# A change to a kernel

A Trainium2 kernel in Tile for eight cores. Each change is traced through the code before it is run; then its result is given, and at the end why.

## The inputs

From the reference program:

~~~python
kernel_name = 'mk_xattn_ffn_d1_seqx_r8_f20e63'
~~~

The reference program's inputs, by name, type and shape, before any split over the cores:

~~~text
x: bfloat16 [16, 128, 256]
fside_S2_0: bfloat16 [128]
ctx_2048: bfloat16 [16, 128, 256]
L0_xattn_k: bfloat16 [16, 256]
L0_ffn_w_gate: bfloat16 [256, 8]
L0_ffn_w1: bfloat16 [8, 256, 512]
L0_ffn_w3: bfloat16 [8, 256, 512]
L0_ffn_w2: bfloat16 [8, 512, 256]
~~~

## The kernel

This version passes the check below.

~~~python
import numpy as np
import ml_dtypes
from concourse import mybir
import concourse.bass as bass
from concourse.libnrt import PhysicalAddress, logical_to_physical_core_id
from concourse.kernels.custom_comms.operand import get_peer_info
F32 = mybir.dt.float32
BF = mybir.dt.bfloat16
ALU = mybir.AluOpType
AF = mybir.ActivationFunctionType
CORES = ("core_a", "core_b", "hbm")
EPS = 1e-5
C = 64
def input_shard_spec():
    return {
        "x": (None, CORES, None),
        "ctx_2048": (None, CORES, None),
        "fside_S2_0": (CORES,),
        "L0_xattn_k": (CORES, None),
    }
def phys_of(arm, q):
    lg = arm.logical - arm.logical % 8 + q
    return PhysicalAddress.from_phys(logical_to_physical_core_id(lg, arm.node_id_4), node_id=arm.node_id_4)
def const_table():
    t = np.zeros((128, 128 * 4 + 64 + 8), np.float32)
    p = np.arange(128)[:, None]
    m = np.arange(128)[None, :]
    t[:, 0:128] = p == m
    t[:, 128:256] = p + m == 127
    t[:, 256:384] = (p % 16) == (m % 16)
    t[:, 384:512] = p <= m
    t[:, 512:576] = np.arange(1, 65)[None, :]
    t[:, 576:584] = -2e-7 * np.arange(8)[None, :]
    return t.astype(ml_dtypes.bfloat16)
def kernel(tc, ins, outs):
    nc = tc.nc
    x, ctx, kk, bias = ins["x"], ins["ctx_2048"], ins["L0_xattn_k"], ins["fside_S2_0"]
    wg, w1, w3, w2 = ins["L0_ffn_w_gate"], ins["L0_ffn_w1"], ins["L0_ffn_w3"], ins["L0_ffn_w2"]
    out = outs[0]
    V = nc.vector
    ctab = nc.inline_tensor(const_table())
    zero = nc.inline_tensor(np.zeros((2, 128), ml_dtypes.bfloat16))
    with (
        tc.sbuf_pool(name="const", bufs=1) as cp,
        tc.sbuf_pool(name="work", bufs=2) as wp,
        tc.tile_pool(name="dr", bufs=1, space=bass.MemoryType.DRAM) as dp,
        tc.psum_pool(name="pbig", bufs=4) as pbig,
        tc.psum_pool(name="pt", bufs=2) as pt,
        tc.psum_pool(name="pacc", bufs=1) as pacc,
    ):
        pad = dp.tile([2, 384], BF, name="pad")
        ct = cp.tile([128, 584], BF, name="ct")
        sk = cp.tile([128, 2], BF, name="sk")
        wgs = cp.tile([128, 2, 8], BF, name="wgs")
        xs = [cp.tile([128, 256], BF, name="xs%d" % h) for h in range(2)]
        cs = [cp.tile([128, 256], BF, name="cs%d" % h) for h in range(2)]
        def rows(t, h):
            return t[:, h * 8:(h + 1) * 8, :].rearrange("b i l -> i b l")
        nc.scalar.dma_start(out=pad[:, 128:384], in_=kk[:, :])
        nc.sync.dma_start(out=xs[0][:], in_=rows(x, 0))
        nc.gpsimd.dma_start(out=pad[:, 0:128], in_=zero[:, :])
        nc.sync.dma_start(out=xs[1][:], in_=rows(x, 1))
        nc.gpsimd.dma_start(out=ct[:, 0:256], in_=ctab[:, 0:256])
        nc.sync.dma_start(out=cs[0][:], in_=rows(ctx, 0))
        nc.sync.dma_start(out=cs[1][:], in_=rows(ctx, 1))
        nc.gpsimd.dma_start(out=wgs[:], in_=wg[:, :].rearrange("(k p) e -> p k e", p=128))
        nc.gpsimd.dma_start(out=ct[:, 256:584], in_=ctab[:, 256:584])
        for h in range(2):
            nc.gpsimd.dma_start(out=sk[:, h:h + 1], in_=bias[h * 8:h * 8 + 8].unsqueeze(1).unsqueeze(2).to_broadcast([8, 16, 1]))
        warm = cp.tile([128, 512], BF, name="warm")
        V.memset(warm[:].bitcast(mybir.dt.uint32), 0)
        epsb = cp.tile([128, 1], F32, name="epsb")
        V.memset(epsb[:], EPS)
        ones = cp.tile([128, 128], BF, name="ones")
        V.memset(ones[:], 1.0 / 256)
        rcv = [cp.tile([128, 8, 256], BF, name="rcv%d" % h) for h in range(2)]
        V.memset(rcv[0][:].bitcast(mybir.dt.uint32), 0)
        V.memset(rcv[1][:, 0:4, :].bitcast(mybir.dt.uint32), 0)
        nc.gpsimd.memset(rcv[1][:, 4:8, :].bitcast(mybir.dt.uint32), 0)
        with tc.collective(replica_groups=[list(range(8))], shared_outs=[rcv[0][:], rcv[1][:]], sems=2) as cc, tc.manual_schedule():
            body(tc, nc, cp, wp, dp, pbig, pt, pacc, rcv, cc, ctab, pad, ct, sk, wgs, xs, cs, warm, epsb, ones,
                 w1, w3, w2, out)
def body(tc, nc, cp, wp, dp, pbig, pt, pacc, rcv, cc, ctab, pad, ct, sk, wgs, xs, cs, warm, epsb, ones, w1, w3, w2, out):
    V, S, T, G, D = nc.vector, nc.scalar, nc.tensor, nc.gpsimd, nc.sync
    gt = [cp.tile([128, 256], BF, name="gt%d" % h) for h in range(2)]
    gn = [cp.tile([128, 256], BF, name="gn%d" % h) for h in range(2)]
    w1s = [cp.tile([128, 2, 2, 512], BF, name="w1s%d" % q) for q in range(4)]
    w3s = [cp.tile([128, 2, 2, 512], BF, name="w3s%d" % q) for q in range(4)]
    w2s = [cp.tile([128, 2, 4, 256], BF, name="w2s%d" % q) for q in range(4)]
    def load_w(q):
        D.dma_start(out=w1s[q][:], in_=w1[2 * q:2 * q + 2].rearrange("e (k p) i -> p e k i", p=128))
        D.dma_start(out=w3s[q][:], in_=w3[2 * q:2 * q + 2].rearrange("e (k p) i -> p e k i", p=128))
        D.dma_start(out=w2s[q][:], in_=w2[2 * q:2 * q + 2].rearrange("e (k p) i -> p e k i", p=128))
    for h in range(2):
        p0 = pad[:]
        D.dma_start(out=gt[h][:], in_=bass.AP(p0.tensor, p0.offset + h * 384 + 1, [[1, 128], [1, 256]]))
    for q in range(4):
        load_w(q)
    S.preload_act_table_set("natural_log_exp_and_others")
    ident = ct[:, 0:128]
    flipm = ct[:, 128:256]
    bmask = ct[:, 256:384]
    tri = ct[:, 384:512]
    iota1 = ct[:, 512:576]
    tie = ct[:, 576:584]
    skf = cp.tile([128, 2], F32, name="skf")
    mh = [cp.tile([128, 128], BF, name="mh%d" % h) for h in range(2)]
    acc = [pacc.tile([128, 512], F32, name="acc%d" % h) for h in range(2)]
    res = [cp.tile([128, 256], F32, name="res%d" % h) for h in range(2)]
    xn = [cp.tile([128, 256], BF, name="xn%d" % h) for h in range(2)]
    P = [[cp.tile([128, 2, C], BF, name="P%d%d" % (h, q)) for q in range(4)] for h in range(2)]
    PTs = [cp.tile([128, 4, 128], BF, name="PTs%d" % h) for h in range(2)]
    wgh = cp.tile([128, 2, 2, 8], BF, name="wgh")
    z = [dict(), dict()]
    def warmup(n, w=512):
        wt = pbig.tile([128, 512], F32, name="wt", tag="big")
        for i in range(n):
            T.matmul(wt[:, 0:w], warm[:, 0:128], warm[:, 0:w], start=True, stop=True)
    def ln_stats(h):
        st = wp.tile([128, 6], F32, name="st")
        mv = wp.tile([128, 2], F32, name="mv")
        rs = wp.tile([128, 1], F32, name="rs")
        V.bn_stats(st[:], xs[h][:])
        V.bn_aggr(mv[:], st[:])
        S.activation(rs[:], mv[:, 1:2], AF.Ln, bias=epsb[:])
        S.activation(rs[:], rs[:], AF.Exp, scale=-0.5)
        z[h].update(mv=mv, rs=rs)
    def ln_apply(h):
        v = cp.tile([128, 256], BF, name="v%d" % h)
        V.tensor_scalar(out=v[:], in0=xs[h][:], scalar1=z[h]["mv"][:, 0:1], scalar2=z[h]["rs"][:, 0:1], op0=ALU.subtract, op1=ALU.mult)
        z[h]["v"] = v
    def trans(h, src, name, evac):
        tp = pt.tile([128, 2, 128], BF, name="tp", tag="t")
        for s in range(2):
            T.transpose(tp[:, s, :], src[:, s * 128:(s + 1) * 128], ident)
        o = cp.tile([128, 2, 128], BF, name="%s%d" % (name, h))
        evac(o[:], tp[:])
        z[h][name] = o
    def toeplitz(h, evac):
        gp = pt.tile([128, 256], F32, name="gp", tag="t")
        T.matmul(gp[:], flipm, gt[h][:], start=True, stop=True)
        evac(gn[h][:], gp[:])
    def gate_prep():
        gm = acc[1][:, 256:264]
        for s in range(2):
            T.matmul(gm, ones[:], wgs[:, s, :], start=s == 0, stop=s == 1)
        wf = wp.tile([128, 2, 8], F32, name="wf")
        V.tensor_tensor(out=wf[:], in0=wgs[:], in1=gm.unsqueeze(1).to_broadcast([128, 2, 8]), op=ALU.subtract)
        V.tensor_scalar(out=wf[:], in0=wf[:], scalar1=1.0 / 30.0, scalar2=None, op0=ALU.mult)
        G.tensor_copy(wgh[:, 0], wf[:])
        G.tensor_tensor(out=wgh[:, 1], in0=wf[:], in1=wgh[:, 0], op=ALU.subtract)
    def kvm(h, s, E=V):
        kv = cp.tile([128, 8, 8, 16], BF, name="kv%d%d" % (h, s))
        E.tensor_tensor(
            out=kv[:],
            in0=z[h]["vT"][:, s, :].rearrange("p (i b) -> p i b", i=8).unsqueeze(2).to_broadcast([128, 8, 8, 16]),
            in1=z[h]["cT"][:, s, :].rearrange("p (j b) -> p j b", j=8).unsqueeze(1).to_broadcast([128, 8, 8, 16]),
            op=ALU.mult)
        z[h]["kv%d" % s] = kv
    def vxm(h):
        vx = wp.tile([128, 256], BF, name="vx")
        G.tensor_tensor(out=vx[:], in0=z[h]["v"][:], in1=cs[h][:], op=ALU.mult)
        z[h]["vx"] = vx
    def upm(h):
        up = pt.tile([128, 256], F32, name="up", tag="t")
        T.matmul(up[:], mh[h][:], z[h]["vx"][:], start=True, stop=True)
        z[h]["up"] = up
    def pum(h):
        pu = wp.tile([128, 256], BF, name="pu")
        V.tensor_tensor(out=pu[:], in0=z[h]["up"][:], in1=cs[h][:], op=ALU.mult)
        z[h]["pu"] = pu
    def resid(h):
        T.matmul(acc[h][:, 0:256], ident, xs[h][:], start=True, stop=False)
    def skipsum(h):
        T.matmul(acc[h][:, 0:256], ident, z[h]["pu"][:], start=False, stop=True)
    def conv(h, s, c):
        y = pbig.tile([128, 4, 8, 16], F32, name="y", tag="big")
        def sl(t):
            return z[h]["kv%d" % t][:, 4 * c:4 * c + 4].rearrange("p i j b -> p (i j b)")
        yo = y[:].rearrange("p i j b -> p (i j b)")
        if s == 0:
            T.matmul(yo, gn[h][:, 0:128], sl(0), start=True, stop=True)
        else:
            T.matmul(yo, gn[h][:, 128:256], sl(0), start=True, stop=False)
            T.matmul(yo, gn[h][:, 0:128], sl(1), start=False, stop=True)
        z[h]["y%d%d" % (s, c)] = y
    def ycopy(h, s, c):
        yb = wp.tile([128, 4, 8, 16], BF, name="yb", bufs=4)
        S.copy(yb[:], z[h]["y%d%d" % (s, c)][:])
        z[h]["y%d%d" % (s, c)] = yb
    def prod(h, s, c):
        src = z[h]["y%d%d" % (s, c)]
        pr = wp.tile([128, 4, 8, 16], BF, name="pr", bufs=4)
        V.tensor_tensor(
            out=pr[:], in0=src[:],
            in1=z[h]["cT"][:, s, c * 64:(c + 1) * 64].rearrange("p (i b) -> p i b", i=4).unsqueeze(2).to_broadcast([128, 4, 8, 16]),
            op=ALU.mult)
        z[h]["pr%d%d" % (s, c)] = pr
    def isum(h, s, c):
        pr = z[h]["pr%d%d" % (s, c)]
        for i in range(4):
            T.matmul(acc[h][:, s * 128:(s + 1) * 128], pr[:, i].rearrange("p j b -> p (j b)"), ident, start=False, stop=False)
    def r_sb(h):
        sb = wp.tile([128, 256], BF, name="sb")
        S.copy(sb[:], acc[h][:, 0:256])
        z[h]["sb"] = sb
    def r_res(h):
        S.copy(res[h][:], acc[h][:, 0:256])
    def r_stats(h):
        sb = z[h]["sb"]
        st = wp.tile([128, 6], F32, name="st2")
        mv = wp.tile([128, 2], F32, name="mv2")
        V.bn_stats(st[:], sb[:])
        z[h].update(mv2=mv, st2=st)
    def r_aggr(h):
        V.bn_aggr(z[h]["mv2"][:], z[h]["st2"][:])
    def r_trans(h, evac=S.copy):
        trans(h, z[h]["sb"], "sT", evac)
    def r_logits(h):
        lg = acc[h][:, 256:264]
        for s in range(2):
            for u in range(2):
                T.matmul(lg, z[h]["sT"][:, s, :], wgh[:, u, s, :], start=s == 0 and u == 0, stop=s == 1 and u == 1)
        z[h]["lg"] = lg
    def r_pick(h, fill=()):
        fill = list(fill)
        def gap():
            if fill:
                fill.pop(0)()
        mv, lg = z[h]["mv2"], z[h]["lg"]
        I32 = mybir.dt.int32
        ve, nv, y0, a1, y1, a2, y2 = [wp.tile([128, 1], F32, name="nw%d" % i) for i in range(7)]
        nr, m8 = [wp.tile([128, 8], F32, name="rt%d" % i) for i in range(2)]
        mask = wp.tile([128, 8], BF, name="mask")
        V.tensor_scalar(out=ve[:], in0=mv[:, 1:2], scalar1=EPS, scalar2=None, op0=ALU.add)
        V.tensor_scalar(out=nv[:], in0=mv[:, 1:2], scalar1=EPS, scalar2=-0.5, op0=ALU.add, op1=ALU.mult)
        V.tensor_scalar(out=y0[:].bitcast(I32), in0=ve[:].bitcast(I32), scalar1=-0.5, scalar2=float(0x5F3759DF), op0=ALU.mult, op1=ALU.add)
        V.scalar_tensor_tensor(out=a1[:], in0=y0[:], scalar=nv[:, 0:1], in1=y0[:], op0=ALU.mult, op1=ALU.mult)
        V.scalar_tensor_tensor(out=nr[:], in0=lg, scalar=y0[:, 0:1], in1=tie, op0=ALU.mult, op1=ALU.add)
        V.scalar_tensor_tensor(out=y1[:], in0=a1[:], scalar=1.5008909, in1=y0[:], op0=ALU.add, op1=ALU.mult)
        gap()
        V.max(m8[:], nr[:])
        V.scalar_tensor_tensor(out=a2[:], in0=y1[:], scalar=nv[:, 0:1], in1=y1[:], op0=ALU.mult, op1=ALU.mult)
        V.tensor_scalar(out=mask[:], in0=nr[:], scalar1=m8[:, 1:2], scalar2=None, op0=ALU.is_ge)
        gap()
        V.scalar_tensor_tensor(out=y2[:], in0=a2[:], scalar=1.5000006, in1=y1[:], op0=ALU.add, op1=ALU.mult)
        gap()
        z[h].update(mask=mask, rs2=y2)
    def r_xn(h):
        V.tensor_scalar(out=xn[h][:], in0=z[h]["sb"][:], scalar1=z[h]["mv2"][:, 0:1], scalar2=z[h]["rs2"][:, 0:1], op0=ALU.subtract, op1=ALU.mult)
    def r_cum(h):
        cum = acc[h][:, 264:272]
        T.matmul(cum, tri, z[h]["mask"][:], start=True, stop=True)
        z[h]["cum"] = cum
    def r_key(h):
        key = wp.tile([128, 8], BF, name="key")
        V.tensor_tensor(out=key[:], in0=z[h]["cum"], in1=z[h]["mask"][:], op=ALU.mult)
        z[h]["key"] = key
    def r_tanh(h):
        t = wp.tile([128, 8], F32, name="rt2")
        S.activation(t[:], z[h]["lg"], AF.Tanh, scale=z[h]["rs2"][:, 0:1])
        z[h]["t"] = t
    def r_P(h, q, E=V):
        E.tensor_tensor(
            out=P[h][q][:],
            in0=iota1.unsqueeze(1).to_broadcast([128, 2, C]),
            in1=z[h]["key"][:, 2 * q:2 * q + 2].unsqueeze(2).to_broadcast([128, 2, C]),
            op=ALU.is_equal)
    def r_w0(h):
        t = z[h]["t"]
        tm, d = [wp.tile([128, 8], F32, name="rw%d" % i) for i in range(2)]
        V.max(tm[:], t[:])
        G.tensor_scalar(out=d[:], in0=t[:], scalar1=tm[:, 0:1], scalar2=None, op0=ALU.subtract)
        z[h]["d"] = d
    def r_w1(h):
        th, den = [wp.tile([128, 8], F32, name="rv%d" % i) for i in range(2)]
        S.activation(th[:], z[h]["d"][:], AF.Tanh, scale=15.0)
        G.tensor_scalar(out=den[:], in0=th[:], scalar1=-1.0, scalar2=1.0, op0=ALU.mult, op1=ALU.add)
        z[h].update(th=th, den=den)
    def r_w2(h):
        th, den = z[h]["th"], z[h]["den"]
        ed = wp.tile([128, 8], F32, name="ed")
        ssum = wp.tile([128, 1], F32, name="ssum")
        z[h].update(ed=ed, ssum=ssum)
        return [
            lambda: V.reciprocal(den[:], den[:]),
            lambda: V.scalar_tensor_tensor(out=ed[:], in0=th[:], scalar=1.0, in1=den[:], op0=ALU.add, op1=ALU.mult, accum_out=ssum[:]),
            lambda: V.reciprocal(ssum[:], ssum[:]),
        ]
    def r_w3(h):
        ed, ssum = z[h]["ed"], z[h]["ssum"]
        w = wp.tile([128, 8], BF, name="w")
        G.tensor_scalar(out=w[:], in0=ed[:], scalar1=ssum[:, 0:1], scalar2=None, op0=ALU.mult)
        PW = [wp.tile([128, 2, C], BF, name="PW%d" % q) for q in range(4)]
        for q in range(4):
            G.tensor_tensor(out=PW[q][:], in0=P[h][q][:], in1=w[:, 2 * q:2 * q + 2].unsqueeze(2).to_broadcast([128, 2, C]), op=ALU.mult)
        z[h]["PW"] = PW
    def r_PT(h):
        ptp = pt.tile([128, 4, 128], BF, name="ptp", tag="t")
        for q in range(4):
            T.transpose(ptp[:, q, :], z[h]["PW"][q][:].rearrange("p e c -> p (e c)"), ident)
        V.tensor_copy(PTs[h][:], ptp[:])
    U = [(0, 0), (1, 0), (2, 0), (0, 1), (1, 1), (3, 0), (2, 1), (3, 1)]
    f = {}
    def gather(k):
        if k >= len(U):
            return
        q, h = U[k]
        xgp = pt.tile([128, 2, 128], F32, name="xgp", tag="t")
        for s in range(2):
            T.matmul(xgp[:, s, :], xn[h][:, s * 128:(s + 1) * 128], P[h][q][:].rearrange("p e c -> p (e c)"), start=True, stop=True)
        xg = wp.tile([128, 2, 128], BF, name="xg", bufs=3)
        S.copy(xg[:], xgp[:])
        f[k, "xg"] = xg
    def hid(k, mid=None):
        if k >= len(U):
            return
        q, h = U[k]
        xg = f[k, "xg"]
        h1 = pbig.tile([128, 2, 4, C], F32, name="h1", tag="big")
        h3 = pbig.tile([128, 2, 4, C], F32, name="h3", tag="big")
        sg = wp.tile([128, 2, 4, C], BF, name="sg")
        for hp, ws in ((h1, w1s[q]), (h3, w3s[q])):
            for e in range(2):
                for ib in range(4):
                    for s in range(2):
                        T.matmul(hp[:, e, ib, :], ws[:, e, s, ib * 128:(ib + 1) * 128], xg[:, s, e * C:(e + 1) * C], start=s == 0, stop=s == 1)
            if hp is h1:
                S.activation(sg[:], h1[:], AF.Silu)
                if mid is not None:
                    mid()
        f[k, "h3"], f[k, "sg"] = h3, sg
    def gate(k):
        if (k, "hh") in f:
            return
        h3, sg = f[k, "h3"], f[k, "sg"]
        hh = wp.tile([128, 2, 4, C], BF, name="hh")
        V.tensor_tensor(out=hh[:], in0=h3[:], in1=sg[:], op=ALU.mult)
        f[k, "hh"] = hh
    def down(k):
        q, h = U[k]
        gate(k)
        hh = f[k, "hh"]
        yp = pt.tile([128, 256], F32, name="yp", tag="t")
        for ib in range(4):
            for e in range(2):
                T.matmul(yp[e * C:(e + 1) * C, :], hh[:, e, ib, :], w2s[q][:, e, ib, :], start=ib == 0, stop=ib == 3)
        ys = wp.tile([128, 256], BF, name="ys", bufs=4)
        S.copy(ys[:], yp[:])
        f[k, "ys"] = ys
    def scatter(k):
        if k < 0:
            return
        q, h = U[k]
        n = [u[1] for u in U[:k]].count(h)
        T.matmul(acc[h][:, 256:512], PTs[h][:, q, :], f[k, "ys"][:], start=n == 0, stop=n == 3)
        if n == 3:
            V.tensor_tensor(out=rcv[h][:, 0, :], in0=acc[h][:, 256:512], in1=res[h][:], op=ALU.add)
            send(h)
    def send(h):
        for arm in tc.SwitchCoreId(engines=[mybir.EngineType.Pool]):
            r = arm.logical % 8
            if r != 0:
                info = get_peer_info(arm.pa, phys_of(arm, 0))
                cc.remote_dma(rcv[h][:, r, :], rcv[h][:, 0, :], remote_sem=cc.sems[h], pid=info.peer_pid,
                              routing_id=info.peer_routing_id, dma_engine_mask=info.peer_dma_mask)
            else:
                cc.wait_entry_barrier(synchronizes=[])
                tot = sum(bin(get_peer_info(phys_of(arm, q), arm.pa).peer_dma_mask).count("1") for q in range(1, 8))
                cc.wait_inc(cc.sems[h], tot, acquire=[rcv[h][:]])
        D.dma_start(
            out=out[:, :, :].rearrange("b (c h j) l -> h j b c l", c=8, h=2, j=8)[h],
            in_=rcv[h][:])
    warmup(7)
    ln_stats(0)
    ln_apply(0)
    ln_stats(1)
    trans(0, cs[0], "cT", V.tensor_copy)
    warmup(1, 256)
    trans(0, z[0]["v"], "vT", V.tensor_copy)
    G.tensor_copy(skf[:], sk[:])
    G.tensor_scalar(out=mh[0][:], in0=bmask, scalar1=skf[:, 0:1], scalar2=None, op0=ALU.mult)
    vxm(0)
    kvm(0, 0)
    toeplitz(0, S.copy)
    trans(1, cs[1], "cT", S.copy)
    kvm(0, 1)
    ln_apply(1)
    G.tensor_scalar(out=mh[1][:], in0=bmask, scalar1=skf[:, 1:2], scalar2=None, op0=ALU.mult)
    vxm(1)
    conv(0, 0, 0)
    conv(0, 0, 1)
    gate_prep()
    conv(0, 1, 0)
    conv(0, 1, 1)
    prod(0, 0, 0)
    ycopy(0, 0, 1)
    trans(1, z[1]["v"], "vT", S.copy)
    kvm(1, 1, G)
    ycopy(0, 1, 0)
    ycopy(0, 1, 1)
    upm(0)
    prod(0, 0, 1)
    resid(0)
    isum(0, 0, 0)
    isum(0, 0, 1)
    toeplitz(1, S.copy)
    S.preload_act_table_set("silu_and_others")
    prod(0, 1, 0)
    isum(0, 1, 0)
    prod(0, 1, 1)
    pum(0)
    isum(0, 1, 1)
    skipsum(0)
    resid(1)
    upm(1)
    kvm(1, 0)
    r_sb(0)
    r_res(0)
    pum(1)
    r_stats(0)
    r_aggr(0)
    r_trans(0)
    conv(1, 0, 0)
    conv(1, 0, 1)
    r_logits(0)
    ycopy(1, 0, 0)
    ycopy(1, 0, 1)
    conv(1, 1, 0)
    r_pick(0)
    conv(1, 1, 1)
    r_cum(0)
    r_xn(0)
    r_key(0)
    ycopy(1, 1, 0)
    ycopy(1, 1, 1)
    r_P(0, 0)
    gather(0)
    prod(1, 0, 0)
    r_P(0, 1)
    prod(1, 0, 1)
    gather(1)
    isum(1, 0, 0)
    prod(1, 1, 0)
    prod(1, 1, 1)
    hid(0, lambda: isum(1, 0, 1))
    isum(1, 1, 0)
    isum(1, 1, 1)
    skipsum(1)
    r_tanh(0)
    for q in range(2, 4):
        r_P(0, q)
    r_sb(1)
    gate(0)
    r_stats(1)
    r_w0(0)
    hid(1, lambda: r_trans(1, V.tensor_copy))
    r_w1(0)
    r_aggr(1)
    r_res(1)
    gather(2)
    r_logits(1)
    r_pick(1, r_w2(0))
    down(0)
    r_w3(0)
    hid(2, lambda: r_cum(1))
    gate(1)
    r_xn(1)
    r_key(1)
    r_P(1, 0)
    r_P(1, 1)
    down(1)
    gather(3)
    r_tanh(1)
    gate(2)
    for q in range(2, 4):
        r_P(1, q)
    r_w0(1)
    r_PT(0)
    hid(3)
    r_w1(1)
    for op in r_w2(1):
        op()
    r_w3(1)
    gather(4)
    down(2)
    scatter(0)
    scatter(1)
    hid(4)
    gather(5)
    down(3)
    scatter(2)
    hid(5, lambda: r_PT(1))
    gather(6)
    down(4)
    scatter(3)
    hid(6)
    gather(7)
    down(5)
    scatter(4)
    hid(7)
    down(6)
    scatter(5)
    down(7)
    scatter(6)
    scatter(7)
~~~

## The check

Each version is built for the chip and then run in the instruction-level simulator with its race detector on. The run must end, and the outputs must be finite and agree with the reference within bounds. A version can fail by a data race, a semaphore race, a deadlock, NaN or inf, wrong values, a read of memory that it has not written, or a refusal by the build. The simulator fills memory that was never written with NaN and refuses most reads of bytes that still belong to an earlier tile. Tile gives a tile its slot at its first write; tiles of one tag take their slots in the order in which the code first writes them, while other ready work may be reordered; a deadlock over slots is found when the kernel is built.

## Change 1, to the kernel above

~~~diff
--- before.py
+++ after.py
@@ -11,6 +11,7 @@
 CORES = ("core_a", "core_b", "hbm")
 EPS = 1e-5
 C = 64
+LIMIT_BITS = 0x42800000
 def input_shard_spec():
     return {
         "x": (None, CORES, None),
@@ -290,6 +291,7 @@
     def r_w3(h):
         ed, ssum = z[h]["ed"], z[h]["ssum"]
         w = wp.tile([128, 8], BF, name="w")
+        z[h]["w"] = w
         G.tensor_scalar(out=w[:], in0=ed[:], scalar1=ssum[:, 0:1], scalar2=None, op0=ALU.mult)
         PW = [wp.tile([128, 2, C], BF, name="PW%d" % q) for q in range(4)]
         for q in range(4):
@@ -357,6 +359,46 @@
         if n == 3:
             V.tensor_tensor(out=rcv[h][:, 0, :], in0=acc[h][:, 256:512], in1=res[h][:], op=ALU.add)
             send(h)
+    def count_over():
+        cnt = acc[1][0:1, 272:288]
+        for h in range(2):
+            T.matmul(cnt[:, h * 8:(h + 1) * 8], tri[:, 127:128], z[h]["mask"][:], start=True, stop=True)
+        most = wp.tile([1, 1], F32, name="most")
+        V.tensor_reduce(out=most[:], in_=cnt, op=ALU.max, axis=mybir.AxisListType.X)
+        z[0]["most"] = most
+    def load_over():
+        z[0]["over"] = nc.values_load(
+            z[0]["most"][:].bitcast(mybir.dt.int32),
+            engines=[mybir.EngineType.PE, mybir.EngineType.DVE, mybir.EngineType.Activation])
+    xT = cp.tile([128, 2, 2, 128], BF, name="xT")
+    wo = cp.tile([128, 2, 8], F32, name="wo")
+    hho = cp.tile([128, 4, 256], BF, name="hho")
+    sgo = cp.tile([128, 2, 256], BF, name="sgo")
+    def late_tokens():
+        with tc.If(z[0]["over"] > LIMIT_BITS):
+            yo = pt.tile([128, 256], F32, name="yo", tag="t")
+            hp = [pbig.tile([128, 2, 256], F32, name="ho%d" % n, tag="big") for n in range(2)]
+            for h in range(2):
+                tp = yo[:, h * 128:(h + 1) * 128].bitcast(BF).rearrange("p (s t) -> p s t", s=2)
+                for s in range(2):
+                    T.transpose(tp[:, s, :], xn[h][:, s * 128:(s + 1) * 128], ident)
+                S.copy(xT[:, :, h, :], tp)
+                V.scalar_tensor_tensor(out=wo[:, h, :], in0=z[h]["key"][:], scalar=float(C), in1=z[h]["w"][:], op0=ALU.is_gt, op1=ALU.mult)
+            for q in range(4):
+                for e in range(2):
+                    for ip in range(2):
+                        for t, ws in ((hp[0], w1s[q]), (hp[1], w3s[q])):
+                            for j in range(2):
+                                ib = 2 * ip + j
+                                for s in range(2):
+                                    T.matmul(t[:, j, :], ws[:, e, s, ib * 128:(ib + 1) * 128], xT[:, s].rearrange("p h t -> p (h t)"), start=s == 0, stop=s == 1)
+                        S.activation(sgo[:], hp[0][:], AF.Silu)
+                        V.tensor_tensor(out=hho[:, 2 * ip:2 * ip + 2, :], in0=hp[1][:], in1=sgo[:], op=ALU.mult)
+                    for h in range(2):
+                        for ib in range(4):
+                            T.matmul(yo[:], hho[:, ib, h * 128:(h + 1) * 128], w2s[q][:, e, ib, :], start=ib == 0, stop=ib == 3)
+                        ex = 2 * q + e
+                        V.scalar_tensor_tensor(out=res[h][:], in0=yo[:], scalar=wo[:, h, ex:ex + 1], in1=res[h][:], op0=ALU.mult, op1=ALU.add)
     def send(h):
         for arm in tc.SwitchCoreId(engines=[mybir.EngineType.Pool]):
             r = arm.logical % 8
@@ -469,6 +511,7 @@
     r_key(1)
     r_P(1, 0)
     r_P(1, 1)
+    count_over()
     down(1)
     gather(3)
     r_tanh(1)
@@ -486,10 +529,12 @@
     down(2)
     scatter(0)
     scatter(1)
+    load_over()
     hid(4)
     gather(5)
     down(3)
     scatter(2)
+    late_tokens()
     hid(5, lambda: r_PT(1))
     gather(6)
     down(4)
~~~

### Trace

1. The diff, hunk by hunk.
   - Adds the constant `LIMIT_BITS = 0x42800000`.
   - `r_w3` keeps `w` as `z[h]["w"]`.
   - `count_over` writes `acc[1][0:1, 272:288]` by PE and a new tile `most` in `wp`.
   - `load_over` reads `most` into registers of PE, DVE and Activation.
   - New `cp` tiles are `xT`, `wo`, `hho` and `sgo`.
   - `late_tokens` is a `tc.If` with `yo` (pool `pt`, tag `t`), two `ho` tiles (pool `pbig`, tag `big`) and updates of `res[h]`.
   - Three calls: `count_over` after `r_P(1, 1)`, `load_over` after `scatter(1)`, `late_tokens` after `scatter(2)`.

2. Is the count right? `tri` is `p <= m`, so column 127 is one on all 128 partitions. With `tri[:, 127:128]` stationary, M = 1, and `mask` [128, 8] moving, the output is [1, 8], one total per expert. h=0 fills columns 272:280 and h=1 fills 280:288, so `cnt` [1, 16] is fully written before `tensor_reduce`. 64.0 in fp32 is 0x42800000, and non-negative floats order as their integer bits do. The test `> LIMIT_BITS` therefore means more than 64 tokens, which matches C = 64. Shapes and the constant agree.

3. Does `start=True` in `acc[1]` hurt another group? The Trainium skill's PSUM page says it clears the written-bits of the bank over the written quadrant, not the data. Groups in that bank at this point:
   - Columns 0:256 closed with `skipsum(1)`; `r_sb(1)` and `r_res(1)` come earlier in code.
   - Logits 256:264 closed in `r_logits(1)`.
   - Counts 264:272 are single matmuls and `r_key(1)` has been issued.
   - `scatter(3)`, k=3 with h=1 and n=0, opens 256:512 later with its own `start`.

   No group is open across the clear. `r_tanh(1)` still reads 256:264 afterwards, and that data is not touched.

4. Could PE, DVE and ACT collide in that bank? `r_key(1)` reads on DVE before, `tensor_reduce` reads after, and `r_tanh(1)` reads on ACT. All name the one tile `acc[1]`, and same-bank pairs of two engines within one tensor are serialised by the framework. `scatter(3)` overwrites 272:288 only after `tensor_reduce`, through the same tracking.

5. Are the late reads of rotating tiles alive? `mask`, `key` and `w` have `bufs=2` in `wp`, and each is allocated once per h, two in all. No third allocation waits for a release, so the longer lives cost nothing. `z[1]["w"]` is set in `r_w3(1)`, which is called before `late_tokens`. `z[0]["mask"]` and `z[1]["mask"]` both exist at `count_over`, since `r_pick(1)` precedes it.

6. Shapes inside the branch.
   - `yo[:, h*128:(h+1)*128]` is 512 B, 256 bf16 values, split as (2, 128). It receives two bf16 transposes with unit step and even runs on 4-byte boundaries, where every element lands at its own address.
   - `S.copy` moves [128, 2, 128] into `xT[:, :, h, :]`, the same shape.
   - `xT[:, s]` flattens to 256 columns. `t[:, j, :]` is 256 fp32, and two of them make 2048 B, one bank.

7. Accumulation in the branch: j=0 runs s=0 start, s=1 stop; j=1 then does the same. The second start clears bits of the finished j=0 only. For `yo`, `ib` runs 0 to 3 with start at 0, after the transposes were copied out; h=1 follows the DVE read of h=0. Trips are q=0,e=0 through q=3,e=1, eight experts, with `ex = 2*q+e` from 0 to 7. `hho` slots 0:2 and 2:4 are filled by `ip` 0 and 1 before the second matmuls read 0..3. Closed by tile dependencies.

8. Operand legality: `scalar_tensor_tensor` on `yo` has one PSUM tensor, `res[h]` in SBUF and a pointer scalar in SBUF, all starting at partition 0. The `hho` product has one PSUM input, `hp[1]`. `wo` takes `key` and `w` from SBUF; keys up to 128 are exact in bf16. No GpSimd instruction is in the branch, so PSUM stays off that engine. The three loaded engines are exactly those the branch uses.

9. Do the new tiles fit the slots? At `late_tokens`, tag `t` has `xgp` of gather 5 and `yp` of `down(3)`, both already copied out in code, so `yo` gets one of 2 slots.
   Tag `big` has 4 slots: `h1(3)` and `h3(3)` are finished, since `gate(3)` ran in `down(3)`; `h1(4)` was read by Silu; `h3(4)` is live until `gate(4)` in `down(4)`. Two `ho` tiles fit.

10. Could `hid(5)` then deadlock? With allocation from free slots, the `ho` slots and that of `h1(4)` give three free ones once the branch ends; `hid(5)` needs two. Under strict rotation `h3(5)` would land on `h3(4)` and wait for `gate(4)`. On DVE, `gate(4)` has before it only the `r_PT(1)` copy, whose transposes precede `h3(5)` on PE. Even then no run-time cycle forms.

11. Is `res[h]` used in time? It is first written by `r_res`, updated in the branch, and read by `scatter` at n==3: k=5 for h=0 and k=7 for h=1. Both follow `late_tokens`. If the branch is skipped, `res` holds the old value; `xT`, `wo`, `hho` and `sgo` have no reader outside, so no unwritten byte is read.

12. Are results altered when the branch runs? `P` matches keys 1 to 64, and `wo` keeps only keys above 64, so no token is counted twice. Whether any expert overflows for the drawn inputs cannot be seen, but either path adds correct terms.

13. `load_over` reads `most` after DVE wrote it, with the framework's wait. How `nc.values_load` and `tc.If` act under `manual_schedule` inside the collective is not decided by printed lines. The new space is about 4 KiB per partition, far from the limit given the 48 KiB of weights.

14. Weighing: no certain fault was found. The riskiest new access is the `ho` pair beside the live `h3(4)`, closed by `gate(3)` inside `down(3)` and the four `pbig` slots. What remains is a builder objection to the conditional. The forecast is that the version passes.

Verdict before the run: it passes the check (chance of passing: 73 in 100).

### Result

The version passed the check.

## Why change 1 passed

A near version deadlocked:

~~~text
concourse.bass_interp.DeadlockException: Deadlock detected!
Tile h1_802 (needed by I-788, BassTileConditionalBlock from kernel.py::374) is waiting for a slot of tag 'big' of pool 'pbig' (bufs=4); only 1 of that tag's slots is held (by h3_734), but this control-flow block can't start until as many are free as its body uses.
If the tiles on a line above must be live at the same time, raise bufs= for their tag or give some of them another tag.
Core 0, ins I-1116, InstMatmult from kernel.py::329 deadlocked waiting for instruction I-788, BassTileConditionalBlock from kernel.py::374 to start in instruction I-1116
[cut]
~~~

From that version to this one:

~~~diff
--- before.py
+++ after.py
@@ -371,35 +371,33 @@
             z[0]["most"][:].bitcast(mybir.dt.int32),
             engines=[mybir.EngineType.PE, mybir.EngineType.DVE, mybir.EngineType.Activation])
+    xT = cp.tile([128, 2, 2, 128], BF, name="xT")
+    wo = cp.tile([128, 2, 8], F32, name="wo")
+    hho = cp.tile([128, 4, 256], BF, name="hho")
+    sgo = cp.tile([128, 2, 256], BF, name="sgo")
     def late_tokens():
         with tc.If(z[0]["over"] > LIMIT_BITS):
-            xT = wp.tile([128, 2, 2, 128], BF, name="xT")
-            wo = wp.tile([128, 2, 8], F32, name="wo")
+            yo = pt.tile([128, 256], F32, name="yo", tag="t")
+            hp = [pbig.tile([128, 2, 256], F32, name="ho%d" % n, tag="big") for n in range(2)]
             for h in range(2):
-                tp = pt.tile([128, 2, 128], BF, name="tp", tag="t")
+                tp = yo[:, h * 128:(h + 1) * 128].bitcast(BF).rearrange("p (s t) -> p s t", s=2)
                 for s in range(2):
                     T.transpose(tp[:, s, :], xn[h][:, s * 128:(s + 1) * 128], ident)
-                S.copy(xT[:, :, h, :], tp[:])
+                S.copy(xT[:, :, h, :], tp)
                 V.scalar_tensor_tensor(out=wo[:, h, :], in0=z[h]["key"][:], scalar=float(C), in1=z[h]["w"][:], op0=ALU.is_gt, op1=ALU.mult)
             for q in range(4):
                 for e in range(2):
-                    hh = wp.tile([128, 4, 256], BF, name="hho")
                     for ip in range(2):
-                        hp = []
-                        for n, ws in (("h1", w1s[q]), ("h3", w3s[q])):
-                            t = pbig.tile([128, 2, 256], F32, name=n, tag="big")
+                        for t, ws in ((hp[0], w1s[q]), (hp[1], w3s[q])):
                             for j in range(2):
                                 ib = 2 * ip + j
                                 for s in range(2):
                                     T.matmul(t[:, j, :], ws[:, e, s, ib * 128:(ib + 1) * 128], xT[:, s].rearrange("p h t -> p (h t)"), start=s == 0, stop=s == 1)
-                            hp.append(t)
-                        sg = wp.tile([128, 2, 256], BF, name="sgo")
-                        S.activation(sg[:], hp[0][:], AF.Silu)
-                        V.tensor_tensor(out=hh[:, 2 * ip:2 * ip + 2, :], in0=hp[1][:], in1=sg[:], op=ALU.mult)
+                        S.activation(sgo[:], hp[0][:], AF.Silu)
+                        V.tensor_tensor(out=hho[:, 2 * ip:2 * ip + 2, :], in0=hp[1][:], in1=sgo[:], op=ALU.mult)
                     for h in range(2):
-                        yp = pt.tile([128, 256], F32, name="yp", tag="t")
                         for ib in range(4):
-                            T.matmul(yp[:], hh[:, ib, h * 128:(h + 1) * 128], w2s[q][:, e, ib, :], start=ib == 0, stop=ib == 3)
+                            T.matmul(yo[:], hho[:, ib, h * 128:(h + 1) * 128], w2s[q][:, e, ib, :], start=ib == 0, stop=ib == 3)
                         ex = 2 * q + e
-                        V.scalar_tensor_tensor(out=res[h][:], in0=yp[:], scalar=wo[:, h, ex:ex + 1], in1=res[h][:], op0=ALU.mult, op1=ALU.add)
+                        V.scalar_tensor_tensor(out=res[h][:], in0=yo[:], scalar=wo[:, h, ex:ex + 1], in1=res[h][:], op0=ALU.mult, op1=ALU.add)
     def send(h):
         for arm in tc.SwitchCoreId(engines=[mybir.EngineType.Pool]):
~~~

The tightest place is the entry to the `tc.If` block, on tag `big` of `pbig` (4 slots). When `late_tokens()` is reached, `h3` of `hid(4)` is still unread: its reader is `gate(4)`, which runs only inside `down(4)`, after the block. The other tiles of the tag have finished, `h3(3)` through `gate(3)` in `down(3)`. So one slot is held and three can be free. The body uses two: `hp = [pbig.tile([128, 2, 256], F32, name="ho%d" % n, tag="big") for n in range(2)]`. It also takes one of the two slots of tag `t`, for `yo`.

The deciding rule comes from the message: a control-flow block cannot start until as many slots are free as its body uses. The near version called `pbig.tile` for `h1` and `h3` inside the loops, 4 × 2 × 2 × 2 = 32 calls. Its message has one slot held, by `h3_734`, and the block still waiting, so its need exceeded three, likely all four. `h3_734` is likely `h3(4)`; its release lay behind the block, hence the cycle. Creating two tiles before the loops and reusing them removes that need. Whether the branch body was taken in the passing run is not shown.

On a chip. No chip run of this version is shown, and a pass in the simulator leaves that open.

The trace in hindsight. The forecast was right, and step 9 decided it: it counts `h3(4)` as the one live tile of tag `big` and fits the two `ho` tiles beside it. Step 9 does not have the rule that the block needs all its body's slots before it starts, but its count of three free against two needed satisfies that rule. Recounted: `n == 3` falls at k=5 and k=7, the weights take 48 KiB, and the new `cp` tiles take 4160 bytes.

Step 10 guessed at two allocation orders, and step 13 left open how `tc.If` and `nc.values_load` act under `manual_schedule`. The pass settles that both build here. Step 12's doubt, whether any expert overflows for these inputs, remains open.

To carry over. When a conditional block is added to a slot-allocated kernel, count the slots of each tag its body uses against those free at its entry, treating as held every tile whose last use must come after the block, as under `manual_schedule` here. Tiles created once before loops inside the block keep that need small.
